# A change to a kernel

A Trainium2 kernel in raw Bass. Each change is traced through the code before it is run; then its result is given, and at the end why.

## The inputs

From the reference program:

~~~python
kernel_name = 'mk_seq_postln_d1_jaxref_r2_ef2616'
_drawn_inputs = setup_inputs
def setup_inputs(seed: int=0):
    np.random.seed(seed)
    _w = jnp.asarray
    def _L0_attn_setup():
        import jax, jax.numpy as jnp
        import numpy as np
        B, N, D = (4, 2048, 512)
        H, M = (16, 128)
        DH = D // H
        def _feature_map(t, omega):
            t_omega = jnp.einsum('bhnd,dm->bhnm', t, omega)
            norm_sq = 0.5 * jnp.sum(t * t, axis=-1, keepdims=True)
            return jnp.exp(t_omega - norm_sq)
        key = jax.random.key(seed)
        ks = jax.random.split(key, 6)
        x = jax.random.normal(ks[0], (B, N, D), dtype=jnp.float32)
        Wqkv = jax.random.normal(ks[1], (D, 3 * D), dtype=jnp.float32) * 0.02
        bqkv = jnp.zeros((3 * D,), dtype=jnp.float32)
        Wout = jax.random.normal(ks[2], (D, D), dtype=jnp.float32) * 0.02
        bout = jnp.zeros((D,), dtype=jnp.float32)
        omega = jax.random.normal(ks[3], (DH, M), dtype=jnp.float32)
        return {'x': x, 'Wqkv': Wqkv, 'bqkv': bqkv, 'Wout': Wout, 'bout': bout, 'omega': omega}
    _L0_attn_in = _L0_attn_setup()
    def _L0_ffn_setup():
        import jax, jax.numpy as jnp
        import numpy as np
        R = 64
        key = jax.random.key(seed)
        k1, k2, k3 = jax.random.split(key, 3)
        B, S, D_IN, D_OUT = (8, 2048, 512, 512)
        x = jax.random.normal(k1, (B, S, D_IN), dtype=jnp.float32)
        weight = jax.random.normal(k2, (D_OUT, D_IN), dtype=jnp.float32) * (1.0 / np.sqrt(D_IN))
        disha = jax.random.normal(k3, (R, D_OUT), dtype=jnp.float32) * 0.01
        return {'x': x, 'weight': weight, 'disha': disha}
    _L0_ffn_in = _L0_ffn_setup()
    _d = {'L0_attn_x': _L0_attn_in['x'], 'L0_attn_Wqkv': _L0_attn_in['Wqkv'], 'L0_attn_bqkv': _L0_attn_in['bqkv'], 'L0_attn_Wout': _L0_attn_in['Wout'], 'L0_attn_bout': _L0_attn_in['bout'], 'L0_attn_omega': _L0_attn_in['omega'], 'L0_ffn_weight': _L0_ffn_in['weight'], 'L0_ffn_disha': _L0_ffn_in['disha']}
    _x0 = _d['L0_attn_x']
    _d['L0_attn_x'] = jax.random.normal(jax.random.fold_in(jax.random.key(seed), 1), (8, 2048, 512), dtype=_x0.dtype)
    del _x0
    return _d
def setup_inputs(seed=0):
    import zlib
    import numpy as np
    out = dict(_drawn_inputs(seed))
    spreads = {'L0_attn_bqkv': (0.0, 0.1), 'L0_attn_bout': (0.0, 0.1)}
    factors = {}
    for name, (base, spread) in spreads.items():
        noise = np.random.default_rng([zlib.crc32(name.encode()), seed]).standard_normal(out[name].shape)
        drawn = base * np.exp(spread * noise) if base else spread * noise
        out[name] = jnp.asarray(drawn.astype(out[name].dtype))
    for name, factor in factors.items():
        out[name] = (out[name] * factor).astype(out[name].dtype)
    return out
~~~

## The kernel

This version passes the check below. Parts that the changes do not touch are left out, as marked.

~~~python
from contextlib import ExitStack
import concourse.bass as bass
from concourse import mybir
F32 = mybir.dt.float32
F16 = mybir.dt.float16
BF16 = mybir.dt.bfloat16
ALU = mybir.AluOpType
ACT = mybir.ActivationFunctionType
B, N, D = 8, 2048, 512
H, M = 16, 128
DH = D // H
P = 128
CHUNK = 512
CPB = N // CHUNK
TPC = CHUNK // P
KB = D // P
G = D // P
HPG = H // G
HALF = CHUNK // 2
W1 = DH + 1
WS = 16.0
NORM_MIN = -60000.0
STACK = 98
NORM_STEP = P // H
MOVES = 16 * (3 * HPG + 2)
LN_EPS = 1e-5
DEN_EPS = 1e-6
ORDER = """
KP0. KF7' KP0 QN' KF8' KV6' Z0' FF1'. KV7' FF1' AT2' KF9' KV8' KP1. NM6' KP1 KF10' NM7' WO2'. KV9'
WO2' AT3' QF0 KF11' KP2. Y2' KV10' Z1' KP2 QP0. KF12' KV11' QF1 QP0 WO3'. KV12' QF2 KF13' WO3' YT2'
KP3. KF14' QF3 KP3 KV13' QF4 KF15' QP1. KV14' Y3' QF5 KN QF6 QP1 FF2'. QF7 KV15' FF2' KFIN' VP0.
YT3' Z2' VP0 NM0 FF3'. FF3' NM1 VP1. AT0 NM2 VP1 QF8 Z3' KF0 NM3 QP2. QP2 KF1 WO0. KV0 QF9 WO0 KF2
VP2. AT1 KV1 QF10 Y0 VP2 KF3 QF11 WO1. QF12 YT0 KV2 QF13 WO1 QF14 QP3. KF4 QF15 XS QP3 KV3 Y1 VP3.
VP3 KV4 FF0. KF5 NM4 FF0 YT1 KV5 KF6 NM5
"""
ORDER_FIRST = """
KP0. KF4' KP0 KV3' KF5' KP1. KFIN' KV4' KF6' KP1 KV5' KF7' KP2. KV6' KF8' KP2 KV7' KF9' KP3. KV8' KF10'
# ... lines 38 to 40 left out
ORDER_K = """
KP0. KF4' KP0 KV3' KF5' KP1. KV4' KF6' KP1 KV5' KF7' KP2. KV6' KF8' KV7' KF9' KP2 KV8' KF10' KP3. KV9' KF11'
KV10' KF12' KP3 KV11' KF13' KV12' KF14' VP0. KV13' KF15' KV14' KN VP0 KV15' VP1. VP1 VP2. VP2 XS KF0
VP3. KF1 KV0 VP3 KF2 KV1 KF3 KV2
"""
ORDER_LAST = """
QN' FF1'. AT2' KF7' NM6' FF1' KV6' KF8' KV7' KF9' Z0' WO2'. KV8' NM7' KF10' KV9' WO2' AT3' KF11' Z1'
QP0. KV10' KF12' QP0 KV11' KV12' Y2' QF0 KF13' KF14' WO3'. YT2' KV13' WO3' QP1. KF15' KV14' QF1 QP1
QF2 Y3' FF2'. YT3' KV15' QF3 KFIN' FF2' QF4 QP2. QF5 QP2 QF6 QF7 Z2' QP3. NM0 QP3 NM1 FF3'. AT0 FF3'
NM2 QF8 NM3 WO0. Z3' QF9 WO0 AT1 QF10 QF11 WO1. Y0 QF12 WO1 QF13 YT0 QF14 QF15 FF0. Y1 FF0 NM4 YT1
NM5
"""
def pieces(text):
    out = []
    for word in text.split():
        kind = word.rstrip(".'0123456789")
        index = int(word[len(kind):].rstrip(".'") or 0)
        halved = kind in ("KP", "VP", "QP", "WO", "FF")
        out.append((kind, index, "first" if word.endswith(".") else "last" if halved else "all",
                    int("'" in word)))
    return out
def later(order, kinds):
    keyed = [(n + kinds.get(p[0], 0) + (0.5 if p[0] in kinds else 0), p) for n, p in enumerate(order)]
    return [p for _, p in sorted(keyed, key=lambda x: x[0])]
PE_ORDERS = [pieces(text) for text in (ORDER_FIRST, ORDER, ORDER_LAST, ORDER_K)]
ENDED = [[p for p in order if p[2] != "first"] for order in PE_ORDERS]
DVE_LAGS = {"AT": 1, "FF": 1, "KF": 1, "KP": 1, "QF": 1, "QN": 2, "QP": 1, "VP": 1, "WO": 2, "YT": 2, "Z": 1}
DVE_ORDERS = [later(order, DVE_LAGS) for order in ENDED]
SP_ORDERS = 4 * [pieces("""
XT NRQ' ST0' ST1' STK LX1 LX0 NRK ST2' ST3' LX3 LX2 STQ
""")]
A_KINDS = ("KP", "VP", "KN", "KF", "KV", "KFIN", "XS", "XT", "STK", "NRK")
Q_KINDS = ("QP", "QN", "STQ", "NRQ")
def build(nc, xt, x, wqkv, bqk, bv, wout, bout, omega, wffn, disha, out):
    ctx = ExitStack()
    with ctx:
        def sb(name, shape, dt):
            return ctx.enter_context(nc.sbuf_tensor(name, shape, dt))
        def ps(name):
            return ctx.enter_context(nc.psum_tensor(name, [P, 512], F32))
        def sem(name):
            return ctx.enter_context(nc.semaphore(name))
        wqkv_hi, wqkv_lo = (sb(f"wqkv_{s}", [P, KB, 3 * D], F16) for s in ("hi", "lo"))
        wout_hi, wout_lo = (sb(f"wout_{s}", [P, KB, D], F16) for s in ("hi", "lo"))
        wffn_hi, wffn_lo = (sb(f"wffn_{s}", [P, KB, D], F16) for s in ("hi", "lo"))
        xt_f = sb("xt_f", [P, KB, CHUNK], F32)
        xt_hi, xt_lo = (sb(f"xt_{s}", [P, CPB, KB, CHUNK], F16) for s in ("hi", "lo"))
# ... lines 88 to 91 left out
        squares = {s: sb(f"squares_{s}", [P, G, CHUNK], F32) for s in "kq"}
# ... lines 93 to 101 left out
        attn = sb("attn", [P, D], F32)
        at_hi, at_lo = (sb(f"at_{s}", [P, KB, P], F16) for s in ("hi", "lo"))
        yt_hi, yt_lo = (sb(f"yt_{s}", [P, 2, KB, P], F16) for s in ("hi", "lo"))
        rows = sb("rows", [P, TPC, D], F32)
        stats = sb("stats", [P, 2, 6], F32)
        mean_var = sb("mean_var", [P, 2, 2, 2], F32)
        rstd = sb("rstd", [P, 2, 2], F32)
        minus_half = sb("minus_half", [P, 1], F32)
        bias_qk = sb("bias_qk", [P, 2 * G], F32)
        bias_qk16 = sb("bias_qk16", [P, 2 * G], F32)
# ... lines 112 to 114 left out
        omega_s = sb("omega_s", [P, M], F16)
        norm_w = sb("norm_w", [P, 32], F32)
        ident = sb("ident", [P, P], F32)
        w_stage = q_feat[:, :, :].rearrange("p h n -> p (h n)").rearrange("p (s n) -> p s n", s=2)
        w_place = [w_stage[:, 0, 0:3 * D], w_stage[:, 1, 0:3 * D]] + \
            [squares[s][:, :, :].rearrange("p g n -> p (g n)")[:, 0:3 * D] for s in "kq"] + \
            [w_stage[:, 0, :], w_stage[:, 1, :]]
        kv_f = squares["k"][:, :, :].rearrange("p g n -> p (g n)")[:, 0:H * W1].rearrange(
# ... lines 123 to 125 left out
        kv_ps = [ps("kv_ps0"), ps("kv_ps1")]
        bank_a, bank_kf = ps("bank_a"), ps("bank_kf")
        bank_qf, bank_nm = ps("bank_qf"), ps("bank_nm")
        bank_x, bank_y = ps("bank_x"), ps("bank_y")
        def bank_of(b, c, kind, i):
            if kind in ("KP", "VP", "KN"):
                if isinstance(b, int) and b == 0:
                    return bank_x if kind == "KN" and shared(b, c) else bank_a if kind == "KN" else bank_y if i % 2 else bank_a
                return bank_a
            return bank_y if kind in ("WO", "FF") else bank_x
        def heads(bank):
            return bank[:, 0:8 * W1].rearrange("p (h w) -> p h w", w=W1)
        SETUP_JOBS = KB + 2
        names = """const_loaded w_hi w_ready pool_const dve_const setup kp_done vp_done kn_done kf_done kv_done
            k_hi k_sq k_lo v_hi_done v_lo_done kn_hi kn_lo k_exp kfl kfin fin_a fin_b fin_c k_stacked
            qp_done qn_done qf_done nm_done at_done wo_done yt_done ff_done q_hi q_sq q_lo qn_hi qn_lo
            q_exp qfl q_stacked den_done rec_done normed at_hi_done at_lo_done yt_hi_done yt_lo_done
            xb_done r1_done st1 ag1 var1 rstd1 y_done r2_done st2 ag2 var2 rstd2 z_done
            xt_loaded xt_hi_done xt_lo_done dve_waited sp_waited""".split()
        S = {n: sem(n) for n in names}
        w_loaded = [sem(f"w_loaded{n}") for n in range(SETUP_JOBS)]
        x_loaded = [sem(f"x_loaded{t}") for t in range(TPC)]
        stored = [sem(f"stored{t}") for t in range(TPC)]
        def wait(eng, name, value):
            if not isinstance(value, int) or value > 0:
                eng.wait_ge(S[name] if isinstance(name, str) else name, value)
        def chunk_of(b, c, kind, back=0):
            first = 0 if kind in A_KINDS else CPB - 1 if kind in Q_KINDS else CPB
            return CPB * b + c - back - first
        def runs(b, c, kind, back=0):
            return not isinstance(b, int) or 0 <= chunk_of(b, c, kind, back) < B * CPB
        def order_at(b, c):
            if not isinstance(b, int):
                return 1
            return 3 if b < 0 or b == 0 and c < CPB - 1 else 0 if b == 0 else 2 if b >= B else 1
        def shared(b, c):
            return order_at(b, c) == 3
        def slots(eng, orders, step):
            def slot(b, c):
                for kind, i, what, back in orders[order_at(b, c)]:
                    if runs(b, c, kind, back) and (kind != "KFIN" or (c - back) % CPB == CPB - 1):
                        step(b, c - back, kind, i, what)
            def iteration(b):
                for c in range(CPB):
                    slot(b, c)
            for b in range(B + 1):
                iteration(b)
            slot(B, CPB)
        block = ctx.enter_context(nc.Block())
        @block.sync
        def _(sp):
            def load_xt(k):
                sp.dma_start(xt_f[:, :, :], xt[k, :, :, :]).then_inc(S["xt_loaded"], 16)
# ... lines 179 to 193 left out
            def carry():
                sp.sem_inc(S["sp_waited"], 1)
            def load_x(b, c, t, n):
                tile = TPC * n + t
                wait(sp, stored[t], 16 * n)
                carry()
                sp.dma_start(rows[:, t, :], x[tile if isinstance(b, int) else sp.snap(tile), :, :]
                             ).then_inc(x_loaded[t], 16)
            def store(b, c, t, n):
                tile = TPC * n + t
                wait(sp, "z_done", tile + 1)
                carry()
                sp.dma_start(out[tile if isinstance(b, int) else sp.snap(tile), :, :], rows[:, t, :]
                             ).then_inc(stored[t], 16)
            def stack_up(s, n, name):
                def rows_of(row, t):
                    for j in range(HPG):
                        sp.dma_start(stack[s][DH * row:DH * (row + 1), :, j, :],
                                     t[DH * j:DH * (j + 1), :, :]).then_inc(S[name], 16)
# ... lines 213 to 219 left out
            def stack_norms(s, n, name):
                wait(sp, f"{s}n_lo", n + 1)
                for r in range(2):
                    sp.dma_start(stack[s][96 + r:97 + r, :, :, :].rearrange("p g j n -> p (g j) n"),
                                 half_norm[0:P:NORM_STEP, r, :]).then_inc(S[name], 16)
            def step(b, c, kind, i, what):
                kA, j, jq = 4 * b + c, 4 * b - 4 + c, 4 * b - 3 + c
                if kind == "XT":
                    n = (kA + 1) % (B * CPB)
                    n = n if isinstance(b, int) else sp.snap(n)
                    wait(sp, "xt_lo_done", kA + 1)
                    carry()
                    load_xt(n)
                elif kind == "STK":
                    stack_up("k", kA, "k_stacked")
                elif kind == "NRK":
                    stack_norms("k", kA, "k_stacked")
                elif kind == "STQ":
                    stack_up("q", jq, "q_stacked")
                elif kind == "NRQ":
                    stack_norms("q", jq, "q_stacked")
                elif kind == "LX":
                    load_x(b, c, i, j)
                elif kind == "ST":
                    store(b, c, i, j)
            slots(sp, SP_ORDERS, step)
            for t in range(TPC):
                sp.wait_ge(stored[t], 16 * B * CPB)
            sp.wait_ge(S["xt_loaded"], 16 * (B * CPB + 1))
        @block.tensor
        def _(pe):
            pe.wait_ge(S["setup"], 1)
            pe.wait_ge(S["pool_const"], 2)
            FREED = {"KP": ("k_lo", 4), "VP": ("v_lo_done", 4), "KN": ("kn_lo", 1), "QP": ("q_lo", 4),
                     "QN": ("qn_lo", 1), "AT": ("at_lo_done", 4), "YT": ("yt_lo_done", 4),
                     "WO": ("r1_done", 4), "FF": ("r2_done", 4)}
            def bank_free(b, c, kind, i):
                bank = bank_of(b, c, kind, i)
                order = ENDED[order_at(b, c)]
                at = next(n for n, p in enumerate(order) if p[:2] == (kind, i))
                there, order = c + order[at][3], order[:at]
                while not isinstance(b, int) and there > -CPB or isinstance(b, int) and CPB * b + there >= 0:
                    for k, n, _, back in reversed(order):
                        where = b + there // CPB if isinstance(b, int) else b
                        if k in FREED and bank_of(where, there % CPB, k, n) is bank and runs(b, there, k, back):
                            name, per = FREED[k]
                            wait(pe, name, per * chunk_of(b, there, k, back) + n + 1)
                            return
                    there -= 1
                    order = ENDED[order_at(b + there // CPB if isinstance(b, int) else b, there % CPB)]
            def twelve(bank, parts, what, done):
                at = [(kb, s, m) for kb in range(KB) for s, m in (("hi", "hi"), ("lo", "hi"), ("hi", "lo"))]
                for n in (range(0, 6) if what == "first" else range(6, 12)):
                    lhs, rhs = parts(*at[n])
                    last = nc.tensor.matmul(bank[:, :], lhs, rhs, start=n == 0, stop=n == 11)
                if what == "last":
                    last.then_inc(S[done], 1)
            w3, xt_p = {"hi": wqkv_hi, "lo": wqkv_lo}, {"hi": xt_hi, "lo": xt_lo}
            at_p, wo_p = {"hi": at_hi, "lo": at_lo}, {"hi": wout_hi, "lo": wout_lo}
            yt_p, wf_p = [{"hi": yt_hi[:, u, :, :], "lo": yt_lo[:, u, :, :]} for u in range(2)], {"hi": wffn_hi, "lo": wffn_lo}
            def norms(bank, done):
                for g in range(G):
                    last = nc.tensor.matmul(bank[32 * g:32 * (g + 1), :],
                                            norm_w[:, :], squares[done[0]][:, g, :], start=True, stop=True,
                                            skip_group_check=True)
                last.then_inc(S[done], 1)
            def step(b, c, kind, i, what):
# ... lines 287 to 303 left out
                elif kind == "KF":
                    t, g = i // G, i % G
                    if i == 0:
                        wait(pe, "k_stacked", MOVES * (kA + 1))
                    wait(pe, "k_exp", 16 * kA + i)
                    for jj in range(HPG):
                        last = nc.tensor.matmul(bank_kf[:, M * jj:M * (jj + 1)],
                                                stack["k"][0:STACK, g, jj, P * t:P * (t + 1)],
                                                omega_s[0:STACK, :], start=True, stop=True)
                    last.then_inc(S["kf_done"], 1)
                elif kind == "KV":
                    t, g = i // G, i % G
                    if g == 0:
                        wait(pe, "v_lo_done", TPC * kA + t + 1)
                    if i == 0 and c == 0:
                        wait(pe, "kfin", b)
                    wait(pe, "kfl", 16 * kA + i + 1)
                    for jj in range(HPG):
                        h = HPG * g + jj
# ... lines 323 to 342 left out
                elif kind == "QN":
                    wait(pe, "q_sq", G * (jq + 1))
                    bank_free(b, c, kind, i)
                    norms(bank_of(b, c, kind, i), "qn_done")
                elif kind == "QF":
                    half, pair = i // 8, i % 8
                    if i == 0:
                        wait(pe, "q_stacked", MOVES * (j + 1))
                    wait(pe, "q_exp", 16 * j + i)
                    for e in range(2):
                        hh = 2 * pair + e
                        last = nc.tensor.matmul(bank_qf[:, HALF * e:HALF * (e + 1)], omega_s[0:STACK, :],
                                                stack["q"][0:STACK, hh % G, hh // G,
                                                           HALF * half:HALF * (half + 1)],
                                                start=True, stop=True)
                    last.then_inc(S["qf_done"], 1)
                elif kind == "NM":
                    t, u = i // 2, i % 2
                    wait(pe, "qfl", 16 * j + 8 * (t // 2 + 1))
                    if i == 0:
                        wait(pe, "kfin", b)
                    wait(pe, "normed", 8 * j + i)
                    for hl in range(8):
                        h = 8 * u + hl
                        hh = G * (h % HPG) + h // HPG
                        pos = slice(P * (t % 2), P * (t % 2 + 1))
                        o = bank_nm[:, W1 * hl:W1 * (hl + 1)]
                        nc.tensor.matmul(o, q_feat_hi[:, hh, pos], kv_hi[:, h, :], start=True, stop=False)
                        nc.tensor.matmul(o, q_feat_hi[:, hh, pos], kv_lo[:, h, :], start=False, stop=False)
                        last = nc.tensor.matmul(o, q_feat_lo[:, hh, pos], kv_hi[:, h, :], start=False,
                                                stop=True)
                    last.then_inc(S["nm_done"], 1)
                elif kind in ("AT", "YT"):
                    if kind == "AT":
                        wait(pe, "normed", 8 * j + 2 * i + 2)
                    else:
                        wait(pe, "y_done", TPC * j + i + 1)
                    bank_free(b, c, kind, i)
                    src = attn[:, :] if kind == "AT" else rows[:, i, :]
                    for kb in range(KB):
                        last = nc.tensor.transpose(bank_x[:, P * kb:P * (kb + 1)],
                                                   src[:, P * kb:P * (kb + 1)], ident[:, :])
                    last.then_inc(S["at_done" if kind == "AT" else "yt_done"], 1)
                elif kind in ("WO", "FF"):
                    if what == "first":
                        wait(pe, "at_lo_done" if kind == "WO" else "yt_lo_done", TPC * j + i + 1)
                        bank_free(b, c, kind, i)
                    l, r = (at_p, wo_p) if kind == "WO" else (yt_p[i % 2], wf_p)
# ... lines 391 to 394 left out
        def _(act):
# ... lines 396 to 403 left out
            def square(s, bank, i, first_bias):
                m = first_bias + i
                nc.scalar.activation(squares[s][:, i, :], bank[:, :], ACT.Square,
                                     bias=bias_qk[:, m:m + 1], scale=1.0 / WS).then_inc(S[f"{s}_sq"], 1)
            def step(b, c, kind, i, what):
                kA, j, jq = 4 * b + c, 4 * b - 4 + c, 4 * b - 3 + c
                if kind == "KP":
                    project("k", bank_of(b, c, kind, i), kA, i, G)
                    if i == 0:
                        wait(act, "kn_done", kA)
                        if c == 1:
                            wait(act, "kfin", b)
                    square("k", bank_of(b, c, kind, i), i, G)
                elif kind == "QP":
                    project("q", bank_x, jq, i, 0)
                    if i == 0:
                        wait(act, "qn_done", jq)
                    square("q", bank_x, i, 0)
                elif kind == "VP":
                    wait(act, "vp_done", TPC * kA + i + 1)
                    if i == 0:
                        wait(act, "kv_done", 16 * kA)
                    nc.scalar.activation(v_hi[:, i, :, 0:DH],
                                         bank_of(b, c, kind, i)[:, :].rearrange("p (h d) -> p h d", d=DH),
                                         ACT.Copy).then_inc(S["v_hi_done"], 1)
                elif kind == "KF":
                    wait(act, "kf_done", 16 * kA + i + 1)
                    wait(act, "kv_done", 16 * kA + i - 1)
                    nc.scalar.activation(k_feat[:, i % 2, :], bank_kf[:, :], ACT.Exp,
                                         scale=1.0 / WS).then_inc(S["k_exp"], 1)
                elif kind == "QF":
                    wait(act, "qf_done", 16 * j + i + 1)
                    if isinstance(b, int) and j == 0 and i == 0:
                        wait(act, "w_ready", SETUP_JOBS)
                    if i % 8 == 0:
                        wait(act, "nm_done", 8 * j + i // 2)
                    pair = i % 8
                    nc.scalar.activation(q_feat[:, 2 * pair:2 * pair + 2, :],
                                         bank_qf[:, :].rearrange("p (e n) -> p e n", e=2), ACT.Exp,
                                         scale=1.0 / WS).then_inc(S["q_exp"], 1)
                elif kind == "AT":
                    wait(act, "at_done", TPC * j + i + 1)
                    wait(act, "wo_done", TPC * j + i)
                    nc.scalar.activation(at_hi[:, :, :], bank_x[:, :].rearrange("p (k n) -> p k n", k=KB),
                                         ACT.Copy).then_inc(S["at_hi_done"], 1)
                elif kind == "YT":
                    wait(act, "yt_done", TPC * j + i + 1)
                    wait(act, "ff_done", TPC * j + i - 1)
                    nc.scalar.activation(yt_hi[:, i % 2, :, :], bank_x[:, :].rearrange("p (k n) -> p k n", k=KB),
                                         ACT.Copy).then_inc(S["yt_hi_done"], 1)
            slots(act, ENDED, step)
        @block.vector
        def _(dve):
# ... lines 457 to 464 left out
            def split_x(slot, k):
                wait(dve, "xt_loaded", 16 * (k + 1))
                v.tensor_copy(xt_hi[:, slot, :, :], xt_f[:, :, :]).then_inc(S["xt_hi_done"], 1)
            def split_w(n, hi, lo):
                v.tensor_scalar(hi, w_place[n], WS, None, ALU.mult).then_inc(S["w_hi"], 1)
                dve.wait_ge(S["w_hi"], n + 1)
                v.scalar_tensor_tensor(out=lo, in0=w_place[n], scalar=WS, in1=hi, op0=ALU.mult,
                                       op1=ALU.subtract).then_inc(S["w_ready"], 1)
# ... lines 473 to 478 left out
            v.tensor_copy(omega_s[0:96, :], omega_f[0:96, :]).then_inc(S["dve_const"], 1)
            v.tensor_scalar(bias_qk16[:, :], bias_qk[:, :], WS, None, ALU.mult).then_inc(S["dve_const"], 1)
            v.tensor_scalar(bias_v16[:, :], bias_v16[:, :], WS, None, ALU.mult).then_inc(S["dve_const"], 1)
            dve.wait_ge(S["dve_const"], 11)
            v.tensor_tensor(omega_s[64:96, :], omega_f[64:96, :], omega_s[64:96, :],
                            ALU.subtract).then_inc(S["dve_const"], 1)
            dve.wait_ge(S["dve_const"], 12)
            dve.wait_ge(S["w_ready"], KB)
            v.memset(den[:, :, :], 1.0).then_inc(S["setup"], 1)
            for n, hi, lo in ((KB, wout_hi, wout_lo), (KB + 1, wffn_hi, wffn_lo)):
                dve.wait_ge(w_loaded[n], 16)
                if n == KB + 1:
                    for kb in range(KB):
                        at = w_place[n][:, D * kb:D * (kb + 1)]
                        v.tensor_tensor(at, at, attn[:, :], ALU.add).then_inc(S["dve_const"], 1)
                    dve.wait_ge(S["dve_const"], 12 + KB)
                split_w(n, *(w[:, :, :].rearrange("p k n -> p (k n)") for w in (hi, lo)))
            def stats_of(src, ln, u, before, value, s_name, a_name, v_name, n):
                dve.wait_ge(before, value)
                v.bn_stats(stats[:, ln, :], src).then_inc(S[s_name], 1)
                dve.wait_ge(S[s_name], n)
                dve.sem_inc(S["dve_waited"], 1)
                v.bn_aggr(mean_var[:, ln, u, :], stats[:, ln, :]).then_inc(S[a_name], 1)
                dve.wait_ge(S[a_name], n)
                v.tensor_scalar(mean_var[:, ln, u, 1:2], mean_var[:, ln, u, 1:2], LN_EPS, None,
                                ALU.add).then_inc(S[v_name], 1)
            def t_low(s, bank, n, i, first_bias):
                wait(dve, f"{s}_sq", G * n + i + 1)
                if i == 0:
                    wait(dve, f"{s}_stacked", MOVES * n)
                m = first_bias + i
                v.scalar_tensor_tensor(out=t_lo[s][:, i, :], in0=bank[:, :], scalar=bias_qk16[:, m:m + 1],
                                       in1=t_hi[s][:, i, :], op0=ALU.add,
                                       op1=ALU.subtract).then_inc(S[f"{s}_lo"], 1)
            def norm_parts(s, bank, n, k_moved, q_moved):
                wait(dve, f"{s}n_done", n + 1)
                wait(dve, "k_stacked", MOVES * k_moved)
# ... lines 516 to 522 left out
            def step(b, c, kind, i, what):
# ... lines 524 to 553 left out
                elif kind == "KFIN":
# ... lines 555 to 567 left out
                    for uu in range(2):
                        dst = kv_f[:, 8 * uu:8 * uu + 8, 0:DH]
                        v.tensor_tensor(dst, heads(kv_ps[uu])[:, :, 0:DH], dst, ALU.add).then_inc(S["fin_b"], 1)
                    wait(dve, "fin_b", 2 * done + 2)
                    v.tensor_copy(kv_hi[:, :, :], kv_f[:, :, :]).then_inc(S["fin_c"], 1)
                    wait(dve, "fin_c", done + 1)
                    v.tensor_tensor(kv_lo[:, :, :], kv_f[:, :, :], kv_hi[:, :, :],
                                    ALU.subtract).then_inc(S["kfin"], 1)
                elif kind == "NM":
                    t, uu = i // 2, i % 2
                    m = 8 * j + i + 1
                    wait(dve, "nm_done", m)
                    src = heads(bank_nm)
                    v.tensor_scalar(den[:, 0, :], src[:, :, DH:W1].rearrange("p h o -> p (h o)"), DEN_EPS,
                                    None, ALU.add).then_inc(S["den_done"], 1)
                    wait(dve, "den_done", m)
                    v.reciprocal(den[:, 1, :], den[:, 0, :]).then_inc(S["rec_done"], 1)
                    wait(dve, "rec_done", m)
                    if uu == 0:
                        wait(dve, "at_done", TPC * j + t)
                    v.tensor_tensor(attn[:, 256 * uu:256 * (uu + 1)].rearrange("p (h d) -> p h d", d=DH),
                                    src[:, :, 0:DH],
# ... lines 590 to 595 left out
                elif kind == "YT":
                    wait(dve, "yt_hi_done", n)
                    v.tensor_tensor(yt_lo[:, u, :, :], bank_x[:, :].rearrange("p (k n) -> p k n", k=KB),
                                    yt_hi[:, u, :, :], ALU.subtract).then_inc(S["yt_lo_done"], 1)
                elif kind == "WO":
                    wait(dve, "wo_done", n)
                    wait(dve, "xb_done", n)
                    v.scalar_tensor_tensor(out=rows[:, i, :], in0=bank_y[:, :], scalar=1.0 / WS / WS,
                                           in1=rows[:, i, :], op0=ALU.mult,
                                           op1=ALU.add).then_inc(S["r1_done"], 1)
                    stats_of(rows[:, i, :], 0, u, S["r1_done"], n, "st1", "ag1", "var1", n)
                elif kind == "Y":
                    wait(dve, "rstd1", n)
                    v.tensor_scalar(rows[:, i, :], rows[:, i, :], mean_var[:, 0, u, 0:1], rstd[:, 0, u:u + 1],
                                    ALU.subtract, ALU.mult).then_inc(S["y_done"], 1)
                elif kind == "FF":
                    wait(dve, "ff_done", n)
                    v.scalar_tensor_tensor(out=rows[:, i, :], in0=bank_y[:, :], scalar=1.0 / WS,
                                           in1=rows[:, i, :], op0=ALU.mult,
                                           op1=ALU.add).then_inc(S["r2_done"], 1)
                    stats_of(rows[:, i, :], 1, u, S["r2_done"], n, "st2", "ag2", "var2", n)
                elif kind == "Z":
                    wait(dve, "rstd2", n)
                    v.tensor_scalar(rows[:, i, :], rows[:, i, :], mean_var[:, 1, u, 0:1], rstd[:, 1, u:u + 1],
                                    ALU.subtract, ALU.mult).then_inc(S["z_done"], 1)
                elif kind == "XS":
                    wait(dve, "qp_done", G * (kA - 2))
                    split_x((c + 1) % CPB, kA + 1)
            slots(dve, DVE_ORDERS, step)
        @block.gpsimd
        def _(pool):
            nc.gpsimd.memset(ident[:, :], 0.0).then_inc(S["pool_const"], 1)
            pool.wait_ge(S["pool_const"], 1)
            nc.gpsimd.affine_select(out=ident[:, :], in_=ident[:, :], compare_op=ALU.not_equal, fill=1.0,
                                    base=0, pattern=[[-1, P]], channel_multiplier=1
# ... lines 631 to 633 left out
            def split_x_low(slot, k):
                wait(pool, "xt_hi_done", k + 1)
                for kb in range(KB):
                    last = nc.gpsimd.tensor_tensor(xt_lo[:, slot, kb, :], xt_f[:, kb, :],
                                                   xt_hi[:, slot, kb, :], ALU.subtract)
                last.then_inc(S["xt_lo_done"], 1)
            def add_bias(j, t):
                wait(pool, x_loaded[t], 16 * (j + 1))
                nc.gpsimd.tensor_tensor(rows[:, t, :], rows[:, t, :], bias_out[:, :],
                                        ALU.add).then_inc(S["xb_done"], 1)
            split_x_low(0, 0)
            BIAS_BEHIND = (("NM", 0), ("NM", 2), ("QF", 12), ("NM", 4))
            def step(b, c, kind, i, what):
                kA, j = 4 * b + c, 4 * b - 4 + c
                if kind in ("WO", "FF"):
                    ln = 0 if kind == "WO" else 1
                    wait(pool, f"var{ln + 1}", TPC * j + i + 1)
                    nc.gpsimd.tensor_tensor(rstd[:, ln, i % 2:i % 2 + 1], mean_var[:, ln, i % 2, 1:2],
                                            minus_half[:, :], ALU.pow).then_inc(S[f"rstd{ln + 1}"], 1)
                elif (kind, i) in BIAS_BEHIND:
                    add_bias(j, BIAS_BEHIND.index((kind, i)))
                elif kind == "XS":
                    split_x_low((c + 1) % CPB, kA + 1)
            slots(pool, ENDED, step)
_OUT_SHAPE = (B, N, D)
def kernel(**inputs):
# ... lines 660 to 674 left out
        "wffn": _np.ascontiguousarray(_np.asarray(inputs["L0_ffn_weight"]).T),
        "disha": _np.ascontiguousarray(inputs["L0_ffn_disha"]),
    }
    nc = _bacc.Bacc("TRN2", target_bir_lowering=False, num_devices=1)
    args = [nc.dram_tensor(n, a.shape, mybir.dt.from_np(a.dtype), kind="ExternalInput").ap()
            for n, a in arrays.items()]
    out = nc.dram_tensor("out", (n_tiles, P, D), F32, kind="ExternalOutput").ap()
# ... lines 682 to 685 left out
~~~

## The check

Each version is built for the chip and then run in the instruction-level simulator with its race detector on. The run must end, and the outputs must be finite and agree with the reference within bounds. A version can fail by a data race, a semaphore race, a deadlock, NaN or inf, wrong values, a read of memory that it has not written, or a refusal by the build. The simulator fills memory that was never written with NaN and refuses most reads of bytes that still belong to an earlier tile.

## Change 1, to the kernel above

~~~diff
--- before.py
+++ after.py
@@ -26,12 +26,12 @@
 LN_EPS = 1e-5
 DEN_EPS = 1e-6
 ORDER = """
-KP0. KF7' KP0 QN' KF8' KV6' Z0' FF1'. KV7' FF1' AT2' KF9' KV8' KP1. NM6' KP1 KF10' NM7' WO2'. KV9'
-WO2' AT3' QF0 KF11' KP2. Y2' KV10' Z1' KP2 QP0. KF12' KV11' QF1 QP0 WO3'. KV12' QF2 KF13' WO3' YT2'
-KP3. KF14' QF3 KP3 KV13' QF4 KF15' QP1. KV14' Y3' QF5 KN QF6 QP1 FF2'. QF7 KV15' FF2' KFIN' VP0.
-YT3' Z2' VP0 NM0 FF3'. FF3' NM1 VP1. AT0 NM2 VP1 QF8 Z3' KF0 NM3 QP2. QP2 KF1 WO0. KV0 QF9 WO0 KF2
-VP2. AT1 KV1 QF10 Y0 VP2 KF3 QF11 WO1. QF12 YT0 KV2 QF13 WO1 QF14 QP3. KF4 QF15 XS QP3 KV3 Y1 VP3.
-VP3 KV4 FF0. KF5 NM4 FF0 YT1 KV5 KF6 NM5
+KP0. KF7' Z0' KP0 QN' KF8' KV6' FF1'. KV7' FF1' AT2' KF9' KV8' KP1. NM6' KP1 Z1' KF10' NM7' WO2'. KV9'
+WO2' AT3' QF0 KF11' KP2. KV10' KP2 QP0. KF12' KV11' QF1 QP0 WO3'. KV12' QF2 KF13' WO3' YT2' KP3. KF14'
+QF3 KP3 KV13' QF4 KF15' QP1. KV14' QF5 KN QF6 QP1 FF2'. QF7 KV15' FF2' KFIN' VP0. YT3' VP0 QP2. NM0 Z2'
+QP2 FF3'. NM1 FF3' VP1. AT0 NM2 VP1 Z3' QF8 KF0 NM3 KF1 WO0. KV0 QF9 WO0 KF2 VP2. AT1 KV1 QF10 VP2 KF3
+QF11 WO1. QF12 YT0 KV2 QF13 WO1 QF14 QP3. KF4 QF15 XS QP3 KV3 VP3. YT1 VP3 KV4 FF0. KF5 NM4 FF0 KV5 KF6
+NM5
 """
 ORDER_FIRST = """
 KP0. KF4' KP0 KV3' KF5' KP1. KFIN' KV4' KF6' KP1 KV5' KF7' KP2. KV6' KF8' KP2 KV7' KF9' KP3. KV8' KF10'
@@ -42,13 +42,18 @@
 KP0. KF4' KP0 KV3' KF5' KP1. KV4' KF6' KP1 KV5' KF7' KP2. KV6' KF8' KV7' KF9' KP2 KV8' KF10' KP3. KV9' KF11'
 KV10' KF12' KP3 KV11' KF13' KV12' KF14' VP0. KV13' KF15' KV14' KN VP0 KV15' VP1. VP1 VP2. VP2 XS KF0
 VP3. KF1 KV0 VP3 KF2 KV1 KF3 KV2
+WM
 """
 ORDER_LAST = """
-QN' FF1'. AT2' KF7' NM6' FF1' KV6' KF8' KV7' KF9' Z0' WO2'. KV8' NM7' KF10' KV9' WO2' AT3' KF11' Z1'
-QP0. KV10' KF12' QP0 KV11' KV12' Y2' QF0 KF13' KF14' WO3'. YT2' KV13' WO3' QP1. KF15' KV14' QF1 QP1
-QF2 Y3' FF2'. YT3' KV15' QF3 KFIN' FF2' QF4 QP2. QF5 QP2 QF6 QF7 Z2' QP3. NM0 QP3 NM1 FF3'. AT0 FF3'
-NM2 QF8 NM3 WO0. Z3' QF9 WO0 AT1 QF10 QF11 WO1. Y0 QF12 WO1 QF13 YT0 QF14 QF15 FF0. Y1 FF0 NM4 YT1
-NM5
+Z0' QN' FF1'. AT2' KF7' NM6' FF1' KV6' KF8' KV7' KF9' Z1' WO2'. KV8' NM7' KF10' KV9' WO2' AT3' KF11'
+QP0. KV10' KF12' QP0 KV11' KV12' QF0 KF13' KF14' WO3'. YT2' KV13' WO3' QP1. KF15' KV14' QF1 QP1 QF2 FF2'.
+YT3' KV15' QF3 FF2' KFIN' QF4 QP2. QF5 QP2 QF6 QF7 Z2' QP3. NM0 QP3 NM1 FF3'. AT0 FF3' NM2 QF8 NM3 Z3'
+QF9 WO0. QF10 WO0 AT1 QF11 QF12 WO1. YT0 QF13 WO1 QF14 QF15 FF0. YT1 FF0 NM4 NM5
+"""
+ORDER_Q = """
+QN' Z0' FF1'. AT2' NM6' FF1' NM7' QP0. QF0 Z1' QP0 WO2'. QF1 WO2' AT3' QF2 WO3'. YT2' QF3 WO3' QP1. QF4 QP1
+FF2'. QF5 QF6 YT3' FF2' QP2. QF7 QP2 Z2' NM0 FF3'. NM1 FF3' AT0 NM2 NM3 QF8 QP3. QF9 QP3 Z3' WO0. QF10 WO0
+AT1 QF11 QF12 WO1. YT0 QF13 WO1 QF14 QF15 FF0. YT1 NM4 FF0 NM5
 """
 def pieces(text):
     out = []
@@ -62,14 +67,14 @@
 def later(order, kinds):
     keyed = [(n + kinds.get(p[0], 0) + (0.5 if p[0] in kinds else 0), p) for n, p in enumerate(order)]
     return [p for _, p in sorted(keyed, key=lambda x: x[0])]
-PE_ORDERS = [pieces(text) for text in (ORDER_FIRST, ORDER, ORDER_LAST, ORDER_K)]
+PE_ORDERS = [pieces(text) for text in (ORDER_FIRST, ORDER, ORDER_LAST, ORDER_K, ORDER_Q)]
 ENDED = [[p for p in order if p[2] != "first"] for order in PE_ORDERS]
-DVE_LAGS = {"AT": 1, "FF": 1, "KF": 1, "KP": 1, "QF": 1, "QN": 2, "QP": 1, "VP": 1, "WO": 2, "YT": 2, "Z": 1}
+DVE_LAGS = {"AT": 1, "FF": 1, "KF": 1, "KFIN": 1, "KP": 1, "QF": 1, "QN": 2, "QP": 1, "VP": 1, "WO": 1, "YT": 1}
 DVE_ORDERS = [later(order, DVE_LAGS) for order in ENDED]
-SP_ORDERS = 4 * [pieces("""
+SP_ORDERS = 5 * [pieces("""
 XT NRQ' ST0' ST1' STK LX1 LX0 NRK ST2' ST3' LX3 LX2 STQ
 """)]
-A_KINDS = ("KP", "VP", "KN", "KF", "KV", "KFIN", "XS", "XT", "STK", "NRK")
+A_KINDS = ("KP", "VP", "KN", "KF", "KV", "KFIN", "XS", "XT", "STK", "NRK", "WM")
 Q_KINDS = ("QP", "QN", "STQ", "NRQ")
 def build(nc, xt, x, wqkv, bqk, bv, wout, bout, omega, wffn, disha, out):
     ctx = ExitStack()
@@ -105,7 +110,9 @@
         rows = sb("rows", [P, TPC, D], F32)
         stats = sb("stats", [P, 2, 6], F32)
         mean_var = sb("mean_var", [P, 2, 2, 2], F32)
-        rstd = sb("rstd", [P, 2, 2], F32)
+        floor = sb("floor", [P, 2], F32)
+        rstd = sb("rstd", [P, 2], F32)
+        shift = sb("shift", [P, 2], F32)
         minus_half = sb("minus_half", [P, 1], F32)
         bias_qk = sb("bias_qk", [P, 2 * G], F32)
         bias_qk16 = sb("bias_qk16", [P, 2 * G], F32)
@@ -116,6 +123,7 @@
         norm_w = sb("norm_w", [P, 32], F32)
         ident = sb("ident", [P, P], F32)
         w_stage = q_feat[:, :, :].rearrange("p h n -> p (h n)").rearrange("p (s n) -> p s n", s=2)
+        ones = squares["q"][:, 0, 0:P]
         w_place = [w_stage[:, 0, 0:3 * D], w_stage[:, 1, 0:3 * D]] + \
             [squares[s][:, :, :].rearrange("p g n -> p (g n)")[:, 0:3 * D] for s in "kq"] + \
             [w_stage[:, 0, :], w_stage[:, 1, :]]
@@ -140,7 +148,7 @@
             k_hi k_sq k_lo v_hi_done v_lo_done kn_hi kn_lo k_exp kfl kfin fin_a fin_b fin_c k_stacked
             qp_done qn_done qf_done nm_done at_done wo_done yt_done ff_done q_hi q_sq q_lo qn_hi qn_lo
             q_exp qfl q_stacked den_done rec_done normed at_hi_done at_lo_done yt_hi_done yt_lo_done
-            xb_done r1_done st1 ag1 var1 rstd1 y_done r2_done st2 ag2 var2 rstd2 z_done
+            xb_done r1_done st1 ag1 floor_done st2 ag2 var2 rstd2 z_done w_summed w_mean w_even pool_pow
             xt_loaded xt_hi_done xt_lo_done dve_waited sp_waited""".split()
         S = {n: sem(n) for n in names}
         w_loaded = [sem(f"w_loaded{n}") for n in range(SETUP_JOBS)]
@@ -157,7 +165,13 @@
         def order_at(b, c):
             if not isinstance(b, int):
                 return 1
-            return 3 if b < 0 or b == 0 and c < CPB - 1 else 0 if b == 0 else 2 if b >= B else 1
+            if b == B:
+                return 4 if alone(b, c) else 2
+            return 3 if b < 0 or b == 0 and c < CPB - 1 else 0 if b == 0 else 1
+        def ended_in(n):
+            return ENDED[order_at(B, CPB) if n >= CPB * (B + 1) else order_at(n // CPB, n % CPB)]
+        def alone(b, c):
+            return b == B and c > 0
         def shared(b, c):
             return order_at(b, c) == 3
         def slots(eng, orders, step):
@@ -252,21 +266,26 @@
             pe.wait_ge(S["pool_const"], 2)
             FREED = {"KP": ("k_lo", 4), "VP": ("v_lo_done", 4), "KN": ("kn_lo", 1), "QP": ("q_lo", 4),
                      "QN": ("qn_lo", 1), "AT": ("at_lo_done", 4), "YT": ("yt_lo_done", 4),
-                     "WO": ("r1_done", 4), "FF": ("r2_done", 4)}
+                     "WO": ("r1_done", 4), "FF": ("z_done", 4)}
             def bank_free(b, c, kind, i):
                 bank = bank_of(b, c, kind, i)
-                order = ENDED[order_at(b, c)]
-                at = next(n for n, p in enumerate(order) if p[:2] == (kind, i))
-                there, order = c + order[at][3], order[:at]
-                while not isinstance(b, int) and there > -CPB or isinstance(b, int) and CPB * b + there >= 0:
-                    for k, n, _, back in reversed(order):
-                        where = b + there // CPB if isinstance(b, int) else b
-                        if k in FREED and bank_of(where, there % CPB, k, n) is bank and runs(b, there, k, back):
+                n = CPB * b + c
+                def before(n):
+                    order = ended_in(n)
+                    return next(((p[3], order[:k]) for k, p in enumerate(order) if p[:2] == (kind, i)), (1, []))
+                back, order = before(n)
+                if back:
+                    n += 1
+                    _, order = before(n)
+                while n >= 0:
+                    for k, m, _, back in reversed(order):
+                        there = divmod(n - back, CPB)
+                        if k in FREED and bank_of(*there, k, m) is bank and runs(*there, k):
                             name, per = FREED[k]
-                            wait(pe, name, per * chunk_of(b, there, k, back) + n + 1)
+                            wait(pe, name, per * chunk_of(*there, k) + m + 1)
                             return
-                    there -= 1
-                    order = ENDED[order_at(b + there // CPB if isinstance(b, int) else b, there % CPB)]
+                    n -= 1
+                    order = ended_in(n)
             def twelve(bank, parts, what, done):
                 at = [(kb, s, m) for kb in range(KB) for s, m in (("hi", "hi"), ("lo", "hi"), ("hi", "lo"))]
                 for n in (range(0, 6) if what == "first" else range(6, 12)):
@@ -311,6 +330,13 @@
                                                 stack["k"][0:STACK, g, jj, P * t:P * (t + 1)],
                                                 omega_s[0:STACK, :], start=True, stop=True)
                     last.then_inc(S["kf_done"], 1)
+                elif kind == "WM":
+                    if kA == 0:
+                        wait(pe, "w_summed", KB)
+                        for kb in range(KB):
+                            last = nc.tensor.matmul(bank_nm[:, :], ones, w_place[KB + 1][:, D * kb:D * (kb + 1)],
+                                                    start=kb == 0, stop=kb == KB - 1)
+                        last.then_inc(S["w_mean"], 1)
                 elif kind == "KV":
                     t, g = i // G, i % G
                     if g == 0:
@@ -348,10 +374,12 @@
                     half, pair = i // 8, i % 8
                     if i == 0:
                         wait(pe, "q_stacked", MOVES * (j + 1))
-                    wait(pe, "q_exp", 16 * j + i)
+                    paired = alone(b, c)
+                    wait(pe, "q_exp", 16 * j + (max(i - 1, 0) if paired else i))
+                    bank = bank_kf if paired and i % 2 else bank_qf
                     for e in range(2):
                         hh = 2 * pair + e
-                        last = nc.tensor.matmul(bank_qf[:, HALF * e:HALF * (e + 1)], omega_s[0:STACK, :],
+                        last = nc.tensor.matmul(bank[:, HALF * e:HALF * (e + 1)], omega_s[0:STACK, :],
                                                 stack["q"][0:STACK, hh % G, hh // G,
                                                            HALF * half:HALF * (half + 1)],
                                                 start=True, stop=True)
@@ -361,12 +389,14 @@
                     wait(pe, "qfl", 16 * j + 8 * (t // 2 + 1))
                     if i == 0:
                         wait(pe, "kfin", b)
-                    wait(pe, "normed", 8 * j + i)
+                    paired = alone(b, c)
+                    wait(pe, "normed", 8 * j + (max(i - 1, 0) if paired else i))
+                    bank = kv_ps[0] if paired and i % 2 else bank_nm
                     for hl in range(8):
                         h = 8 * u + hl
                         hh = G * (h % HPG) + h // HPG
                         pos = slice(P * (t % 2), P * (t % 2 + 1))
-                        o = bank_nm[:, W1 * hl:W1 * (hl + 1)]
+                        o = bank[:, W1 * hl:W1 * (hl + 1)]
                         nc.tensor.matmul(o, q_feat_hi[:, hh, pos], kv_hi[:, h, :], start=True, stop=False)
                         nc.tensor.matmul(o, q_feat_hi[:, hh, pos], kv_lo[:, h, :], start=False, stop=False)
                         last = nc.tensor.matmul(o, q_feat_lo[:, hh, pos], kv_hi[:, h, :], start=False,
@@ -376,7 +406,7 @@
                     if kind == "AT":
                         wait(pe, "normed", 8 * j + 2 * i + 2)
                     else:
-                        wait(pe, "y_done", TPC * j + i + 1)
+                        wait(pe, "r1_done", TPC * j + i + 1)
                     bank_free(b, c, kind, i)
                     src = attn[:, :] if kind == "AT" else rows[:, i, :]
                     for kb in range(KB):
@@ -439,8 +469,13 @@
                         wait(act, "nm_done", 8 * j + i // 2)
                     pair = i % 8
                     nc.scalar.activation(q_feat[:, 2 * pair:2 * pair + 2, :],
-                                         bank_qf[:, :].rearrange("p (e n) -> p e n", e=2), ACT.Exp,
+                                         (bank_kf if alone(b, c) and i % 2 else bank_qf)[:, :].rearrange(
+                                             "p (e n) -> p e n", e=2), ACT.Exp,
                                          scale=1.0 / WS).then_inc(S["q_exp"], 1)
+                elif kind == "Z":
+                    wait(act, "rstd2", TPC * j + i + 1)
+                    nc.scalar.activation(rows[:, i, :], bank_y[:, :], ACT.Identity, bias=shift[:, i % 2:i % 2 + 1],
+                                         scale=rstd[:, i % 2:i % 2 + 1]).then_inc(S["z_done"], 1)
                 elif kind == "AT":
                     wait(act, "at_done", TPC * j + i + 1)
                     wait(act, "wo_done", TPC * j + i)
@@ -487,21 +522,30 @@
             v.memset(den[:, :, :], 1.0).then_inc(S["setup"], 1)
             for n, hi, lo in ((KB, wout_hi, wout_lo), (KB + 1, wffn_hi, wffn_lo)):
                 dve.wait_ge(w_loaded[n], 16)
-                if n == KB + 1:
-                    for kb in range(KB):
-                        at = w_place[n][:, D * kb:D * (kb + 1)]
-                        v.tensor_tensor(at, at, attn[:, :], ALU.add).then_inc(S["dve_const"], 1)
-                    dve.wait_ge(S["dve_const"], 12 + KB)
-                split_w(n, *(w[:, :, :].rearrange("p k n -> p (k n)") for w in (hi, lo)))
-            def stats_of(src, ln, u, before, value, s_name, a_name, v_name, n):
-                dve.wait_ge(before, value)
+                if n == KB:
+                    split_w(n, *(w[:, :, :].rearrange("p k n -> p (k n)") for w in (hi, lo)))
+            v.memset(ones, 1.0 / D).then_inc(S["dve_const"], 1)
+            for kb in range(KB):
+                at = w_place[KB + 1][:, D * kb:D * (kb + 1)]
+                v.tensor_tensor(at, at, attn[:, :], ALU.add).then_inc(S["dve_const"], 1)
+            dve.wait_ge(S["dve_const"], 13 + KB)
+            dve.wait_ge(S["pool_const"], 2)
+            for kb in range(KB):
+                at = w_place[KB + 1][:, D * kb + P * kb:D * kb + P * (kb + 1)]
+                v.tensor_tensor(at, at, ident[:, :], ALU.add).then_inc(S["w_summed"], 1)
+            def even_w():
+                dve.wait_ge(S["w_mean"], 1)
+                for kb in range(KB):
+                    at = w_place[KB + 1][:, D * kb:D * (kb + 1)]
+                    v.tensor_tensor(at, at, bank_nm[:, :], ALU.subtract).then_inc(S["w_even"], 1)
+                dve.wait_ge(S["w_even"], KB)
+                split_w(KB + 1, *(w[:, :, :].rearrange("p k n -> p (k n)") for w in (wffn_hi, wffn_lo)))
+            def stats_of(src, ln, u, s_name, a_name, n):
                 v.bn_stats(stats[:, ln, :], src).then_inc(S[s_name], 1)
                 dve.wait_ge(S[s_name], n)
                 dve.sem_inc(S["dve_waited"], 1)
                 v.bn_aggr(mean_var[:, ln, u, :], stats[:, ln, :]).then_inc(S[a_name], 1)
                 dve.wait_ge(S[a_name], n)
-                v.tensor_scalar(mean_var[:, ln, u, 1:2], mean_var[:, ln, u, 1:2], LN_EPS, None,
-                                ALU.add).then_inc(S[v_name], 1)
             def t_low(s, bank, n, i, first_bias):
                 wait(dve, f"{s}_sq", G * n + i + 1)
                 if i == 0:
@@ -577,7 +621,7 @@
                     t, uu = i // 2, i % 2
                     m = 8 * j + i + 1
                     wait(dve, "nm_done", m)
-                    src = heads(bank_nm)
+                    src = heads(kv_ps[0] if alone(b, c) and i % 2 else bank_nm)
                     v.tensor_scalar(den[:, 0, :], src[:, :, DH:W1].rearrange("p h o -> p (h o)"), DEN_EPS,
                                     None, ALU.add).then_inc(S["den_done"], 1)
                     wait(dve, "den_done", m)
@@ -603,21 +647,21 @@
                     v.scalar_tensor_tensor(out=rows[:, i, :], in0=bank_y[:, :], scalar=1.0 / WS / WS,
                                            in1=rows[:, i, :], op0=ALU.mult,
                                            op1=ALU.add).then_inc(S["r1_done"], 1)
-                    stats_of(rows[:, i, :], 0, u, S["r1_done"], n, "st1", "ag1", "var1", n)
-                elif kind == "Y":
-                    wait(dve, "rstd1", n)
-                    v.tensor_scalar(rows[:, i, :], rows[:, i, :], mean_var[:, 0, u, 0:1], rstd[:, 0, u:u + 1],
-                                    ALU.subtract, ALU.mult).then_inc(S["y_done"], 1)
+                    wait(dve, "r1_done", n)
+                    wait(dve, "var2", n - 2)
+                    stats_of(rows[:, i, :], 0, u, "st1", "ag1", n)
+                    v.tensor_scalar(floor[:, u:u + 1], mean_var[:, 0, u, 1:2], LN_EPS, WS * WS * LN_EPS,
+                                    ALU.add, ALU.mult).then_inc(S["floor_done"], 1)
                 elif kind == "FF":
                     wait(dve, "ff_done", n)
-                    v.scalar_tensor_tensor(out=rows[:, i, :], in0=bank_y[:, :], scalar=1.0 / WS,
-                                           in1=rows[:, i, :], op0=ALU.mult,
-                                           op1=ALU.add).then_inc(S["r2_done"], 1)
-                    stats_of(rows[:, i, :], 1, u, S["r2_done"], n, "st2", "ag2", "var2", n)
-                elif kind == "Z":
-                    wait(dve, "rstd2", n)
-                    v.tensor_scalar(rows[:, i, :], rows[:, i, :], mean_var[:, 1, u, 0:1], rstd[:, 1, u:u + 1],
-                                    ALU.subtract, ALU.mult).then_inc(S["z_done"], 1)
+                    wait(dve, "rstd2", n - 2)
+                    stats_of(bank_y[:, :], 1, u, "st2", "ag2", n)
+                    wait(dve, "floor_done", n)
+                    v.tensor_tensor(mean_var[:, 1, u, 1:2], mean_var[:, 1, u, 1:2], floor[:, u:u + 1],
+                                    ALU.add).then_inc(S["var2"], 1)
+                elif kind == "WM":
+                    if kA == 0:
+                        even_w()
                 elif kind == "XS":
                     wait(dve, "qp_done", G * (kA - 2))
                     split_x((c + 1) % CPB, kA + 1)
@@ -645,11 +689,15 @@
             BIAS_BEHIND = (("NM", 0), ("NM", 2), ("QF", 12), ("NM", 4))
             def step(b, c, kind, i, what):
                 kA, j = 4 * b + c, 4 * b - 4 + c
-                if kind in ("WO", "FF"):
-                    ln = 0 if kind == "WO" else 1
-                    wait(pool, f"var{ln + 1}", TPC * j + i + 1)
-                    nc.gpsimd.tensor_tensor(rstd[:, ln, i % 2:i % 2 + 1], mean_var[:, ln, i % 2, 1:2],
-                                            minus_half[:, :], ALU.pow).then_inc(S[f"rstd{ln + 1}"], 1)
+                if kind == "FF":
+                    u = i % 2
+                    wait(pool, "var2", TPC * j + i + 1)
+                    wait(pool, "z_done", TPC * j + i - 1)
+                    nc.gpsimd.tensor_tensor(rstd[:, u:u + 1], mean_var[:, 1, u, 1:2], minus_half[:, :],
+                                            ALU.pow).then_inc(S["pool_pow"], 1)
+                    wait(pool, "pool_pow", TPC * j + i + 1)
+                    nc.gpsimd.tensor_scalar(shift[:, u:u + 1], mean_var[:, 1, u, 0:1], rstd[:, u:u + 1], -1.0,
+                                            ALU.mult, ALU.mult).then_inc(S["rstd2"], 1)
                 elif (kind, i) in BIAS_BEHIND:
                     add_bias(j, BIAS_BEHIND.index((kind, i)))
                 elif kind == "XS":
@@ -675,7 +723,7 @@
         "wffn": _np.ascontiguousarray(_np.asarray(inputs["L0_ffn_weight"]).T),
         "disha": _np.ascontiguousarray(inputs["L0_ffn_disha"]),
     }
-    nc = _bacc.Bacc("TRN2", target_bir_lowering=False, num_devices=1)
+    nc = _bacc.Bacc("TRN2", target_bir_lowering=False, num_devices=1, dynamic_dma_scratch_size=4096)
     args = [nc.dram_tensor(n, a.shape, mybir.dt.from_np(a.dtype), kind="ExternalInput").ap()
             for n, a in arrays.items()]
     out = nc.dram_tensor("out", (n_tiles, P, D), F32, kind="ExternalOutput").ap()
~~~

### Trace

1. The diff in its own order:
- ORDER and ORDER_LAST lose Y and move Z; ORDER_K gains WM; ORDER_Q is new.
- PE_ORDERS has five entries. DVE_LAGS gains KFIN, drops Z, and cuts WO to 1. A_KINDS gains WM.
- `floor`, `rstd` and `shift` are `[P, 2]`; `ones` aliases `squares["q"]`.
- Semaphores `var1 rstd1 y_done r2_done` go; `floor_done w_summed w_mean w_even pool_pow` come.
- `order_at` and `bank_free` are rewritten, `ended_in` and `alone` are new; FF is freed by `z_done`.
- PE: WM writes bank_nm; QF and NM alternate with bank_kf and kv_ps[0] when `alone`; YT waits `r1_done`.
- ACT: QF bank choice, and a new Z from bank_y into rows.
- DVE: setup of wffn, `even_w`, WO/FF statistics.
- Pool: pow, then shift. The constructor gets a scratch size.

2. Does the new algebra give the same layer norm? Setup adds `attn` and then `ident` at columns `D*kb + P*kb`, which is row kb*128+p meeting column kb*128+p, so the residual sits in the weight. WM forms column means with `1.0 / D` and `even_w` subtracts them, so the mean of r1 cancels. bank_y is then 16·(r1−mu)·W. The true denominator, scaled, is var(bank_y) + 256·eps·(var1+eps); `floor` is (var1 + LN_EPS)·(WS·WS·LN_EPS). Z gives bank_y·rstd − mean·rstd. The values agree.

3. Who writes `ones` and w_place[5] before WM reads them? `dve.wait_ge(S["w_ready"], KB)` precedes the memset, so split 3 has finished reading squares q. dve_const was 12; one memset plus four adds makes 17 = 13 + KB. The ident adds follow `pool_const` 2 and raise w_summed to 4, which PE awaits. WM runs only for kA 0. `even_w` waits w_mean, and its split waits w_even 4, with w_hi reaching 6. All bytes are ordered.

4. Can later users overwrite these aliases early? squares q is first written by ACT at jq=0, slot 3, after a QP matmul; PE matmuls complete in program order, as the Trainium skill states, so WM is past. q_feat holds w_place[5] until `wait(act, "w_ready", SETUP_JOBS)`, that is 6, before the first QF activation. The first NM in bank_nm waits qfl, which follows that q_exp, so `even_w` has read the bank. `project` is partly left out; the order above does not need its text.

5. Can WM deadlock? On DVE, WM is last in slot 0: KF3 with lag 1.5 falls between KV2 and WM. Everything PE needs before WM is therefore ahead of the wait on w_mean.

6. Is bank_y safe when the FF reader becomes ACT? Tile n: DVE bn_stats reads after ff_done, var2, Pool rstd2, ACT Z, z_done. The next bank_y writer waits z_done from bank_free, and that covers both readers. In ORDER: FF1' then Z1' before WO2'; FF2' then Z2' before FF3'; FF3' then Z3' before WO0; FF0 then Z0' before FF1'. ORDER_LAST and ORDER_Q keep the same pattern. No PE wait precedes the ACT piece that meets it.

7. Does the rewritten bank_free find the right predecessor? For FF1' in slot 32, c is −1, n=31; ORDER says back 1, so n becomes 32 and the prefix is ORDER_LAST's. For the final slot, 36, `ended_in` gives order 4; chunk 36 is rejected by `runs`, and primed pieces give chunk 35−4=31. At n=0 a primed piece yields chunk −1 and is rejected. Between the two halves of a piece no other user of its bank appears: `FF2'. QF5 QF6 YT3' FF2'` mixes bank_y and bank_x, and `QP1. KV14' QF5 KN QF6 QP1` mixes bank_x and bank_a.

8. Do the alternating banks collide? `alone` receives c after back is taken off, so NM7' of chunk c=0 in slot 33 stays on bank_nm for PE and DVE alike. QF i waits q_exp 16j+i−1, which means piece i−2 has left the same bank; i=1 waits 16j, covering piece 15 of the chunk before. bank_kf's last KF15' is covered by PE's kfl wait at KV15' in slot 32. kv_ps[0] was read by KFIN' in slot 32; NM0 waits kfin 8 before NM1 writes. NM i=2 waits 8j+1, so NM0 is evacuated. Each group starts with start=True.

9. With PE now one NM ahead, is `den` still ordered? Where `alone` holds, the nm_done for m of an odd NM now implies only normed m−2. In ORDER_Q, NM2 and NM3 are neighbours apart from AT0, and reciprocal m rewrites den[:,1] after the multiply m−1 presumably reads it (its operand line is left out). den[:,0] is covered by the rec_done wait. For den[:,1] this is a write after a read on VectorE alone; the skill calls that queue strict FIFO, with the next op held until the pipe drains, and its warning concerns read-after-write. Both dependent reads, of den_done and rec_done, keep their waits. This closes by the wait on den_done, which VectorE's op m raises behind the multiply m−1, with a little doubt about how strictly the detector treats it.

10. Statistics buffers. bn_aggr of FF tile n writes mean_var[1,u] after rstd2 n−2, which Pool raises at shift, itself behind pool_pow. Pool rewrites rstd and shift after z_done of tile n−2. floor is rewritten after var2 n−2. FF2' precedes WO0 and FF3' precedes WO1, so those self-waits are met by earlier issue. No stale read is left.

11. rows: Y's removal drops its waits. PE YT waits r1_done directly; Z overwrites rows after ff_done through var2, and after floor_done, so the transpose and the bn_stats read are past. Stores wait z_done tile+1, and Z0' to Z3' run in order.

12. Slot-level loops: SP holds at ST1' until Z1', ahead of STK; STK feeds KF0, which comes later in PE order. Pool's bias at NM0 needs LX0, behind ST1'; Z1' is earlier, and FF3' needs only Z1' on Pool. bias 2 at QF12 needs ST3', so Z3', which precedes QF12. NM3 behind QF8: ACT's QF8 waits nm_done 4, while PE's KF0 needs only earlier k_exp, so NM3 issues.

13. Operands: `even_w` has one PSUM input; bn_stats reads 512 fp32; Pool touches only SBUF; ACT takes `[P,1]` scale and bias. Tiles grow by 8 bytes, semaphores by one to about 81. The visible DMAs come from SP, so the smaller scratch has no visible user; the Trainium skill does not say more of this argument.

14. The forecast is a pass. The riskiest new access is the odd NM in kv_ps[0] with its one-ahead PE, closed by `wait(pe, "kfin", b)` and the normed wait. Residual doubt lies with `den` and left-out lines.

Verdict before the run: it passes the check (chance of passing: 81 in 100).

### Result

The version passed the check.

## Why change 1 passed

A near version deadlocked:

~~~text
DeadlockException: Deadlock detected!
simulate(): machine quiescent with 7 timeline(s) still parked — deadlock:
  Core 0: DVE waits for PE, PE waits for DVE.
  Core 0: DVE is stuck at I-43529 (TensorScalarPtr, kernel.py:625): nm_done (Sem128) is 236 and must be >= 237. PE I-29234 (Matmult, kernel.py:402) would add 1, but comes 24 instructions after I-29210, where PE is stuck; 19 more instructions would add to it.
  Core 0: PE is stuck at I-29210 (EventSemaphore, just before kernel.py:400): qfl (Sem139) is 479 and must be >= 480. DVE I-43536 (TensorTensor, kernel.py:596) would add 1, but comes 4 instructions after I-43529, where DVE is stuck; 32 more instructions would add to it.
[cut]
~~~

From that version to this one:

~~~diff
--- before.py
+++ after.py
@@ -54,5 +54,5 @@
 QN' Z0' FF1'. AT2' NM6' FF1' NM7' QP0. QF0 Z1' QP0 WO2'. QF1 WO2' AT3' QF2 WO3'. YT2' QF3 WO3' QP1. QF4 QP1
 FF2'. QF5 QF6 YT3' FF2' QP2. QF7 QP2 Z2' NM0 FF3'. NM1 FF3' AT0 NM2 NM3 QF8 QP3. QF9 QP3 Z3' WO0. QF10 WO0
-AT1 QF11 QF12 WO1. YT0 QF13 WO1 QF14 QF15 FF0. NM4 YT1 FF0 NM5
+AT1 QF11 QF12 WO1. YT0 QF13 WO1 QF14 QF15 FF0. YT1 NM4 FF0 NM5
 """
 def pieces(text):
~~~

The tightest place is the tail of `ORDER_Q`, once `DVE_LAGS` is applied. `"QF": 1` moves DVE's QF15 step one and a half places back in the list without the `"first"` halves. With `QF15 FF0. YT1 NM4 FF0`, QF15 lands after YT1's old place and before NM4. DVE therefore raises the last qfl before its NM4 step waits on nm_done.

In the near version, `NM4 YT1` puts NM4 directly behind QF15, so the lag moves QF15 past it. The message fits chunk j = 29, the first chunk for which `alone` holds (b = 8, c = 1).
- DVE waits for nm_done 8·29+4+1 = 237 and sees 236.
- PE's NM4 waits for qfl 16·29+16 = 480 and sees 479, one short. That count's next increment, I-43536, stands four instructions behind DVE's own wait at I-43529.
- The 24 instructions from I-29210 to I-29234 match NM's 8·3 matmuls.

The deciding rule comes from the code: an engine issues its list in order, so DVE's lagged QF15 must precede its NM4, because `wait(pe, "qfl", 16 * j + 8 * (t // 2 + 1))` makes PE's NM4 need it. The message confirms it. In the passing ORDER and ORDER_LAST, YT1 also stands between QF15 and NM4.

The trace in hindsight. Steps 6, 8 and 10 carried the pass, closing the bank and statistics reuse. None applied the lag to QF15 against NM4, the risk the near version shows; step 12 sought cycles through SP and Pool, but of QF against NM it looked only at NM3 with QF8.

Step 12, "PE's KF0 needs only earlier k_exp", is false: i = 0 also has `wait(pe, "k_stacked", MOVES * (kA + 1))`, which the same step had noted.

Step 1 lists the WO lag cut but omits that YT also falls from 2 to 1. Step 7's "chunk 36" is a slot number: for AT, WO, YT and FF the chunk that `runs` rejects there is 36 − 4 = 32.

Step 9 rested on a left-out operand ("presumably") and step 13 partly on left-out DMA lines. The pass shows that the checker's race detector does not report `den` in this kernel, where the den_done wait stands between the multiply m−1 and reciprocal m; it does not show that strict FIFO alone would do. It settles the scratch-size doubt for this build; behaviour on a chip was not run. Step 9 also left out that a next VectorE op that is not held starts before the pipe has drained.

To carry over. When per-engine lists are derived from one order by lags, write out the lagged list around each moved piece, and check that a step waiting on another engine does not stand before the same engine's increment which that other engine needs first.
